# A change to a kernel

A Trainium2 kernel in raw Bass. Each change is traced through the code before it is run; then its result is given, and at the end why.

## The inputs

The reference program's inputs, by name, type and shape:

~~~text
L0_attn_x: float32 [1, 1024, 256]
L0_attn_w_qkv: float32 [256, 768]
L0_attn_w_out: float32 [256, 256]
L0_attn_decay_param: float32 [16]
L0_ffn_router_w: float32 [8, 256]
L0_ffn_w_gate_up: float32 [8, 256, 1024]
L0_ffn_w_down: float32 [8, 512, 256]
L0_ffn_shared_gate_up: float32 [256, 1024]
L0_ffn_shared_down: float32 [512, 256]
~~~

## The kernel

This version passes the check below. Parts that the changes do not touch are left out, as marked.

~~~python
from contextlib import ExitStack
import concourse.bass as bass
from concourse import mybir
ALU = mybir.AluOpType
ACT = mybir.ActivationFunctionType
AX = mybir.AxisListType
F32 = mybir.dt.float32
F32R = mybir.dt.float32r
BF16 = mybir.dt.bfloat16
I32 = mybir.dt.int32
P = 128
HEADS = 16
EPS_LN = 1e-5
EPS_DEN = 1e-6
SLOTS = 144
SQ = 32
NSQ = (SLOTS + SQ - 1) // SQ
WARM = 12
STRIP = 32
POOL_SCALED = 3
def build(nc, x, w_qkv, w_out, decay_param, router_w, w_gate_up, w_down, shared_gate_up, shared_down, out):
    _, T, D = x.shape
    E, _, F2 = w_gate_up.shape
    F = F2 // 2
    NT = T // P
    KC = D // P
    FC = F // P
    NH = T // 512
    TH = NT // NH
    HC = HEADS // KC
    HD = D // HEADS
    TILES = (T + E * (SLOTS - 1)) // SLOTS
    STEPS = (T - 1) // SLOTS
    ROWS = (TILES + 2) * SLOTS + NSQ * SQ
    x_rows = x.rearrange("a (i p) d -> p (a i) d", p=P)
    out_rows = out.rearrange("a (i p) d -> p (a i) d", p=P)
    sorted_rows = nc.dram_tensor("sorted_rows", (ROWS, D), F32, kind="Internal").ap()
    with ExitStack() as ctx:
        def sb(name, shape, dt):
            return ctx.enter_context(nc.sbuf_tensor(name, shape, dt))
        def sem(name):
            return ctx.enter_context(nc.semaphore(name))
        ident = sb("ident", [P, P], F32)
        before = sb("before", [P, P], BF16)
        ones = sb("ones", [P, P], BF16)
        nothing = sb("nothing", [P, P], BF16)
        eps = sb("eps", [P, 1], F32)
        root_eps = sb("root_eps", [P, 1], F32)
        head_of = sb("head_of", [P, P // HC, HC], F32)
        head_row = sb("head_row", [P, P], F32R)
        low_row4 = sb("low_row4", [P, P // STRIP], F32)
        low_row = sb("low_row", [P, 1], F32)
        high_row = sb("high_row", [P, 1], F32)
        spread = sb("spread", [HEADS, KC, P], F32)
        em = sb("em", [P, E], F32)
        em_int = sb("em_int", [P, E], I32)
        steps_int = sb("steps_int", [P, E, STEPS + 1], I32)
        steps = sb("steps", [P, E, STEPS + 1], F32)
        restart = sb("restart", [P, E, NT], F32)
        ones8 = sb("ones8", [P, E], F32)
        ZK = 16
        ZW = ROWS * D // P // ZK
        zeros = sb("zeros", [P, ZW], F32)
        x_sb = sb("x_sb", [P, NT, D], F32)
        xn = sb("xn", [P, NT, D], F32)
        bn = sb("bn", [P, NT, 6], F32)
        mv = sb("mv", [P, NT, 2], F32)
        ve = sb("ve", [P, NT], F32)
        sd = sb("sd", [P, NT], F32)
        rs = sb("rs", [P, NT], F32)
        rt = sb("rt", [P, NT], F32)
        rstd = sb("rstd", [P, NT], F32)
        shift = sb("shift", [P, NT], F32)
        xT_hi = sb("xT_hi", [P, KC, T], F32R)
        xT_lo = sb("xT_lo", [P, KC, T], F32R)
        xT_raw = sb("xT_raw", [P, KC, T], F32)
        router = sb("router", [E, D], F32)
        rT = sb("rT", [P, KC, STRIP], F32)
# ... lines 79 to 100 left out
        gone = sb("gone", [P, NT], F32)
        gate = sb("gate", [P, NT], F32)
        wqkv = sb("wqkv", [P, KC, 3 * D], F32)
        wqkv_hi = sb("wqkv_hi", [P, KC, 3 * D], F32R)
# ... lines 105 to 110 left out
        decay = sb("decay", [P, KC], F32)
        ez = sb("ez", [P, 2, 512], F32)
        rz = sb("rz", [P, 2, 512], F32)
        q_sb = sb("q_sb", [P, KC, T], F32)
        ksum = sb("ksum", [P, KC, T], F32)
        kvsum = sb("kvsum", [P, KC, T], F32)
        att_hi = sb("att_hi", [P, KC, T], F32R)
        att_lo = sb("att_lo", [P, KC, T], F32R)
        sgu = sb("sgu", [P, KC, F2], F32)
        sgu_hi = sb("sgu_hi", [P, KC, F2], F32R)
        sgu_lo = sb("sgu_lo", [P, KC, F2], F32R)
        sdn = sb("sdn", [P, FC, D], F32)
        hT_hi = [sb(f"hT_hi{n}", [P, FC, 512], F32R) for n in range(NH)]
        hT_lo = [sb(f"hT_lo{n}", [P, FC, 512], F32R) for n in range(NH)]
        gu = [sb(f"gu{p}", [P, KC, F2], F32) for p in range(2)]
        dn = [sb(f"dn{p}", [P, FC, D], F32) for p in range(2)]
        xgT = sb("xgT", [P, KC, NSQ * SQ], F32)
        yrow = sb("yrow", [P, 3, NSQ, SQ * KC], F32)
        gu_of = [gu[0][:, :, :], gu[1][:, :, :], xT_raw[:, :, :]]
        dn_of = [dn[0][:, :, :], dn[1][:, :, :], ez[:, :, :].rearrange("p b t -> p (b t)").rearrange("p (f d) -> p f d", f=FC)]
        early = wqkv[:, :, :].rearrange("p c n -> p (c n)")
        xg = early[:, 0:NSQ * SQ * KC].rearrange("p (j f) -> p j f", j=NSQ)
        hr = early[:, 2 * D:2 * D + FC * SLOTS].rearrange("p (f s) -> p f s", f=FC)
        lrow = early[:, 0:512]
        second_hi = wqkv_hi[:, :, :].rearrange("p c n -> p (c n)")
        second_lo = wqkv_lo[:, :, :].rearrange("p c n -> p (c n)")
        sdn_hi = second_hi[:, 0:FC * D].rearrange("p (f d) -> p f d", f=FC)
        sdn_lo = second_lo[:, 0:FC * D].rearrange("p (f d) -> p f d", f=FC)
        wout_hi = second_hi[:, FC * D:(FC + KC) * D].rearrange("p (c d) -> p c d", c=KC)
        wout_lo = second_lo[:, FC * D:(FC + KC) * D].rearrange("p (c d) -> p c d", c=KC)
        h_sb = sgu[:, 0, :].rearrange("p (b t) -> p b t", b=2)
        den_h = sgu[:, 1, 0:512]
# ... lines 143 to 145 left out
        def silu_of(k):
            return (act_sb if k == LAST else silu_early)[:, k % 2, :]
        y_tok = q_sb[:, :, :].rearrange("p c (j d) -> p (c j) d", d=D)
        ps = ctx.enter_context(nc.psum_tensor("ps", [P, 8, 512], F32))
        LROW = 4
        ROUTE = 5
# ... lines 152 to 156 left out
        s_x = [sem(f"s_x{n}") for n in range(TH // 2, 2 * NH)]
        s_router = sem("s_router")
        s_dec = sem("s_dec")
        s_wk = sem("s_wk")
        s_wv = sem("s_wv")
        s_wq = sem("s_wq")
        s_wout = sem("s_wout")
        s_sgu = sem("s_sgu")
        s_sdn = sem("s_sdn")
        s_gu = [sem(f"s_gu{p}") for p in range(3)]
        s_dn = [sem(f"s_dn{p}") for p in range(3)]
        s_zero = sem("s_zero")
        s_const = sem("s_const")
        s_var = sem("s_var")
        s_sd = sem("s_sd")
        s_rstd = sem("s_rstd")
        s_xn = sem("s_xn")
        s_xna = sem("s_xna")
        s_xT = sem("s_xT")
        s_rT = sem("s_rT")
        s_rhi = sem("s_rhi")
# ... lines 178 to 185 left out
        s_logit = sem("s_logit")
        s_top = sem("s_top")
        s_gexp = sem("s_gexp")
        s_chosen = sem("s_chosen")
        s_rank = sem("s_rank")
        s_slot = sem("s_slot")
        s_plan = sem("s_plan")
        s_xs = sem("s_xs")
        s_xsp = sem("s_xsp")
        s_scatter = sem("s_scatter")
        s_whk = sem("s_whk")
        s_whq = sem("s_whq")
        s_whv = sem("s_whv")
        s_wlk = sem("s_wlk")
        s_wlv = sem("s_wlv")
        s_wlq = sem("s_wlq")
        s_dece = sem("s_dece")
        s_dech = sem("s_dech")
        s_decay = sem("s_decay")
# ... lines 205 to 227 left out
        s_phi = sem("s_phi")
        s_plo = sem("s_plo")
# ... lines 230 to 237 left out
        s_gup = sem("s_gup")
        s_silu = sem("s_silu")
        s_hr = sem("s_hr")
        s_down = sem("s_down")
        s_yrow = sem("s_yrow")
        s_ystore = [sem(f"s_ystore{b}") for b in range(2)]
# ... lines 244 to 256 left out
        block = ctx.enter_context(nc.Block())
        gu_dram = w_gate_up.rearrange("e (p c) n -> e p c n", c=KC)
        dn_dram = w_down.rearrange("e (c p) n -> e p c n", p=P)
        LAST = NH * FC - 1
        gate_bank = [5, 0, 2, 5, 0, 2, 4, 2]
        DEN = 6
        HROW = 6
        spread_bank = [0, 1, 4, 7]
        att_of_bank = {0: 1, 1: 2, 4: 3, 7: 4}
        rden_hi = att_hi[:, 0, 0:512]
        rden_split = att_lo[:, 0, 0:512]
        GATE = (0, 2, 4)
        UP = (1, 3, 7)
        PARTS = ((0, 1), (2,), (3,))
        SILU_AT = ((0, 0), (1, 0), (1, SLOTS))
        bank_user = {3: 0, 4: 1, 5: 2, 6: 3}
        def three(o, w_hi, w_lo, m_hi, m_lo, start, stop):
            nc.tensor.matmul(o, w_hi, m_hi, start=start, stop=False)
            nc.tensor.matmul(o, w_hi, m_lo, start=False, stop=False)
            return nc.tensor.matmul(o, w_lo, m_hi, start=False, stop=stop)
        def silu_part(h):
            row, col = SILU_AT[h]
            return act_sb[:, row, col:col + len(PARTS[h]) * SLOTS]
        def row_store(eng, t, b, q, s_store):
            rows = sorted_rows[bass.ds(t * (NSQ * SQ) - NSQ * SQ, NSQ * SQ), q * SQ * KC:(q + 1) * SQ * KC]
            eng.dma_start(rows.rearrange("(j p) f -> p j f", p=SQ), yrow[q * SQ:(q + 1) * SQ, b, :, :]).then_inc(s_store, 16)
        @block.sync
        def _(sp):
            def x_load(n):
                two = slice(2 * n, 2 * n + 2)
                sp.dma_start(x_sb[:, two, :], x_rows[:, two, :]).then_inc(s_x[n - TH // 2], 16)
            def w_load(j, s_w):
                cols = slice(j * D, (j + 1) * D)
                sp.dma_start(wqkv[:, :, cols], w_qkv.rearrange("(c p) n -> p c n", p=P)[:, :, cols]).then_inc(s_w, 16)
            for i in range(0, TH, 2):
                sp.dma_start(x_sb[:, i, :], x_rows[:, i, :]).then_inc(s_xt[i], 16)
            w_load(1, s_wk)
            sp.wait_ge(s_xt[TH - 2], 16)
            sp.wait_ge(s_xt[TH - 1], 16)
            w_load(2, s_wv)
            x_load(2)
            x_load(3)
            w_load(0, s_wq)
            sp.wait_ge(s_wq, 16)
            sp.dma_start(sgu[:, :, :], shared_gate_up.rearrange("(c p) n -> p c n", p=P)).then_inc(s_sgu, 16)
            sp.wait_ge(s_const, 1)
            sp.dma_start(sorted_rows.rearrange("r d -> (r d)").rearrange("(p k w) -> p k w", p=P, k=ZK),
                         zeros[:, :].unsqueeze(1).broadcast_to([P, ZK, ZW])).then_inc(s_zero, 16)
            sp.dma_start(sdn[:, :, :], shared_down.rearrange("(c p) n -> p c n", p=P)).then_inc(s_sdn, 16)
            sp.dma_start(wout[:, :, :], w_out.rearrange("(c p) n -> p c n", p=P)).then_inc(s_wout, 16)
            def expert_load(e):
                sp.dma_start(gu_of[e][:, :, :], gu_dram[e]).then_inc(s_gu[e], 16)
                sp.dma_start(dn_of[e][:, :, :], dn_dram[e]).then_inc(s_dn[e], 16)
            for e in range(2):
                expert_load(e)
            ends = []
            def sorted_load(first, s_load):
                for q in range(P // SQ):
                    rows = sorted_rows[bass.ds(first, NSQ * SQ), q * SQ * KC:(q + 1) * SQ * KC]
                    sp.dma_start(xg[q * SQ:(q + 1) * SQ, :, :], rows.rearrange("(j p) f -> p j f", p=SQ)).then_inc(s_load, 16)
            def rows_of(e):
                ends.append(sp.value_load(plan[0:1, e:e + 1], min_val=e + 1, max_val=TILES))
                with sp.Fori(ends[e - 1] if e else 0, ends[e]) as t:
                    sp.wait_ge(s_xgc, t + 2)
                    sorted_load(t * SLOTS + 3 * SLOTS, s_xg)
            def refill(e):
                p = e % 3
                rows_of(e)
                done = ends[e]
                sp.wait_ge(s_gup, 3 * done)
                sp.dma_start(gu_of[p][:, :, :], gu_dram[e + 3]).then_inc(s_gu[p], 16)
                sp.wait_ge(s_down, done)
                sp.dma_start(dn_of[p][:, :, :], dn_dram[e + 3]).then_inc(s_dn[p], 16)
            sp.wait_ge(s_scatter, 16 * NT)
            sp.wait_ge(s_wlk, 1)
            sp.wait_ge(s_wlv, 1)
            sp.wait_ge(s_wlq, 1)
            sorted_load(SLOTS, s_xg0)
            sp.wait_ge(s_lrow, 1)
            sp.wait_ge(s_q, 2 * NH)
            expert_load(2)
            sp.wait_ge(s_plan, 1)
            sp.wait_ge(s_xgc, 1)
            sorted_load(2 * SLOTS, s_xg)
            for e in range(E - 3):
                refill(e)
            for e in range(E - 3, E):
                rows_of(e)
            sp.wait_ge(s_lastrow, 1)
            for q in range(2):
                row_store(sp, ends[7], 1, q, s_ylast_sp)
            sp.wait_ge(s_xg, 64 * ends[7] + 64)
            for i in range(1, NT, 2):
                sp.wait_ge(s_fin, i + 1)
                sp.dma_start(out_rows[:, i, :], x_sb[:, i, :]).then_inc(s_out, 16)
            sp.wait_ge(s_out, 16 * NT)
        @block.gpsimd
        def _(pool):
            pool.memset(eps[:, :], EPS_LN)
            pool.memset(zeros[:, :], 0.0).then_inc(s_const, 1)
            pool.memset(ident[:, :], 0.0).then_inc(s_const, 1)
            pool.memset(ones[:, :], 1.0).then_inc(s_const, 1)
            pool.memset(nothing[:, :], 0.0)
            pool.memset(head_of[:, :, :], 1.0).then_inc(s_const, 1)
            pool.memset(spread[:, :, :], 1.0).then_inc(s_const, 1)
            pool.memset(rT[:, :, :], 0.0).then_inc(s_rclear, 1)
            pool.wait_ge(s_const, 5)
            pool.affine_select(out=ident[:, :], in_=ident[:, :], compare_op=ALU.not_equal, fill=1.0,
                               base=0, pattern=[[-1, P]], channel_multiplier=1).then_inc(s_const, 1)
# ... lines 366 to 389 left out
            pool.tensor_copy(steps[:, :, 1:], steps_int[:, :, 1:]).then_inc(s_const, 1)
            pool.memset(steps[:, :, 0:1], -1.0).then_inc(s_const, 1)
            pool.memset(low_row4[:, :], 1.0).then_inc(s_const, 1)
            pool.wait_ge(s_const, 20)
            pool.affine_select(out=low_row4[:, :], in_=low_row4[:, :], compare_op=ALU.is_ge, fill=0.0,
                               base=-HC, pattern=[[-STRIP, P // STRIP]], channel_multiplier=1).then_inc(s_const, 1)
            pool.wait_ge(s_const, 21)
            pool.affine_select(out=low_row4[:, :], in_=low_row4[:, :], compare_op=ALU.is_ge, fill=0.0,
                               base=2 * HC - 1, pattern=[[STRIP, P // STRIP]], channel_multiplier=-1).then_inc(s_const, 1)
            pool.wait_ge(s_whq, 1)
            pool.tensor_tensor(wqkv_lo[:, :, 0:D], wqkv[:, :, 0:D], wqkv_hi[:, :, 0:D].bitcast(F32), ALU.subtract).then_inc(s_wlq, 1)
            pool.wait_ge(s_xlo, KC + 1)
            pool.tensor_tensor(xT_raw[:, 0, 512:], xT_hi[:, 0, 512:].bitcast(F32), xT_lo[:, 0, 512:].bitcast(F32), ALU.add).then_inc(s_xraw_pool, 1)
            pool.wait_ge(s_xT, NH * KC)
            pool.wait_ge(s_slot, 1)
            for i in range(POOL_SCALED):
                pool.tensor_scalar(xn[:, i, :], xn[:, i, :], gate[:, i:i + 1], None, ALU.mult).then_inc(s_xsp, 1)
            pool.wait_ge(s_zero, 16)
            for i in range(NT):
                if i < POOL_SCALED:
                    pool.wait_ge(s_xsp, i + 1)
                else:
                    pool.wait_ge(s_xs, i + 1 - POOL_SCALED)
                pool.indirect_dma_start(sorted_rows, bass.IndirectOffsetOnAxis(ap=slot_row[:, i:i + 1], axis=0),
                                        xn[:, i, :], None).then_inc(s_scatter, 16)
            pool.wait_ge(s_plan, 1)
            total = pool.value_load(plan[0:1, E - 1:E], min_val=E, max_val=TILES)
            for t in range(1, E - 1):
                pool.wait_ge(s_yrow, t + 1)
                for q in range(P // SQ):
                    row_store(pool, t, (t - 1) % 2, q, s_ystore[(t - 1) % 2])
            with pool.Fori(E - 1, total) as t:
                pool.wait_ge(s_yrow, t + 1)
                for q in range(P // SQ):
# ... lines 424 to 432 left out
            for i in range(NT):
                pool.indirect_dma_start(y_tok[:, i, :], None, sorted_rows,
                                        bass.IndirectOffsetOnAxis(ap=done_row[:, i:i + 1], axis=0)).then_inc(s_gather[i], 16)
            for i in range(NT):
                pool.wait_ge(s_gather[i], 16)
        @block.scalar
        def _(act):
            A = nc.scalar.activation
            def norm(n):
                act.wait_ge(s_rstd, n + 1)
                for i in range(n * TH + 3, (n + 1) * TH):
                    A(xn[:, i, :], x_sb[:, i, :], ACT.Identity, scale=rstd[:, i:i + 1], bias=shift[:, i:i + 1]).then_inc(s_xna, 1)
            def x_hi(n):
                for c in range(KC):
                    act.wait_ge(s_xT, n * KC + c + 1)
                    A(xT_hi[:, c, n * 512:(n + 1) * 512], ps[:, 4 + c, :], ACT.Copy).then_inc(s_xhi, 1)
# ... lines 449 to 454 left out
            act.wait_ge(s_var, 1)
            A(sd[:, 0:TH], mv[:, 0:TH, 1], ACT.Sqrt, bias=eps[:, 0:1]).then_inc(s_sd, 1)
            act.wait_ge(s_wk, 16)
            A(wqkv_hi[:, :, D:2 * D], wqkv[:, :, D:2 * D], ACT.Copy).then_inc(s_whk, 1)
# ... lines 459 to 469 left out
            for c in range(KC):
                act.wait_ge(s_xlo, c + 1)
                A(xT_raw[:, c, 0:512], ps[:, 4 + c, :], ACT.Copy).then_inc(s_xraw_act, 1)
            act.wait_ge(s_var, 2)
            A(sd[:, TH:NT], mv[:, TH:NT, 1], ACT.Sqrt, bias=eps[:, 0:1]).then_inc(s_sd, 1)
            act.wait_ge(s_dec, 16)
            A(dec_e[:, :], dec_in[:, :], ACT.Exp, scale=-1.0).then_inc(s_dece, 1)
            norm(1)
            x_hi(1)
            def scale_tokens(tiles):
                act.wait_ge(s_slot, 1)
                for i in tiles:
                    A(xn[:, i, :], xn[:, i, :], ACT.Identity, scale=gate[:, i:i + 1]).then_inc(s_xs, 1)
            for a in range(2 * NH):
                for j, t in ((0, 3 * a), (1, 3 * a + 2)):
# ... lines 485 to 488 left out
                    act.wait_ge(s_relu, 2 * a + j + 1)
                    A(ez[:, j, :], rz[:, j, :], ACT.Exp, scale=-1.0).then_inc(s_er, 1)
                    if t in (2, 5):
                        c = t // 3
# ... lines 493 to 505 left out
            def hidden_hi(k):
                act.wait_ge(s_sh, k + 1)
                A(hT_hi[k // FC][:, k % FC, :], h_sb[:, k % 2, :], ACT.Copy).then_inc(s_shh, 1)
            def gate_silu(k):
                act.wait_ge(s_sg, 2 * k + 1)
                if k >= 2:
                    act.wait_ge(s_sh, k - 1)
                A(silu_of(k), ps[:, gate_bank[k], :], ACT.Silu).then_inc(s_ss, 1)
            act.wait_ge(s_plan, 1)
            for k in range(LAST):
                gate_silu(k)
                if k == 0:
                    total = act.value_load(plan[0:1, E - 1:E], min_val=E, max_val=TILES)
                if k == FC - 1:
                    act.wait_ge(s_sdn, 16)
                    A(sdn_hi, sdn[:, :, :], ACT.Copy).then_inc(s_phi, 1)
                if k == FC:
                    act.wait_ge(s_wout, 16)
                    A(wout_hi, wout[:, :, :], ACT.Copy).then_inc(s_phi, 1)
                if k >= 1:
                    hidden_hi(k - 1)
                if k == FC + 1:
                    act.wait_ge(s_den, 1)
                    A(den_h, ps[:, DEN, :], ACT.Copy).then_inc(s_denc, 1)
            def expert_tile(t):
                for h in range(3):
                    act.wait_ge(s_gup, 3 * t + (h + 1))
                    A(silu_part(h), ps[:, GATE[h], 0:len(PARTS[h]) * SLOTS], ACT.Silu).then_inc(s_silu, 1)
            hidden_hi(LAST - 1)
            expert_tile(0)
            expert_tile(1)
            expert_tile(2)
            expert_tile(3)
            expert_tile(4)
            act.wait_ge(s_rden, 4)
            A(rden_hi, rden, ACT.Identity, scale=high_row[:, 0:1]).then_inc(s_rhigh, 1)
            expert_tile(5)
            expert_tile(6)
            with act.Fori(E - 1, total) as t:
                expert_tile(t)
            def attention_hi(g):
                c, cols = g % KC, slice(g // KC * 512, (g // KC + 1) * 512)
                act.wait_ge(s_att, g + 1)
                A(att_hi[:, c, cols], kvsum[:, c, cols], ACT.Copy).then_inc(s_atth, 1)
            act.wait_ge(s_lastrow, 1)
            for q in range(2, P // SQ):
# ... lines 552 to 562 left out
        def _(dve):
            steps_done = [0]
            def mark(ins):
                steps_done[0] += 1
                ins.then_inc(s_dve, 1)
                return steps_done[0]
            def need(step):
                dve.wait_ge(s_dve, step)
            def link(ins):
                need(mark(ins))
            V = nc.vector
            def statistics(i):
                if i < TH:
                    dve.wait_ge(s_xt[i], 16)
                elif i % 2 == 0:
                    dve.wait_ge(s_x[(i - TH) // 2], 16)
                return V.bn_stats(bn[:, i, :], x_sb[:, i, :])
            def aggregate(i):
                return V.bn_aggr(mv[:, i, :], bn[:, i, :])
            def variances(n, tiles):
                for i in tiles:
                    ins = aggregate(i)
                ins.then_inc(s_var, 1)
                dve.wait_ge(s_var, n + 1)
                h = slice(n * TH, (n + 1) * TH)
                V.tensor_scalar(ve[:, h], mv[:, h, 1], EPS_LN, None, ALU.add)
            def normalise(n):
                h = slice(n * TH, (n + 1) * TH)
                dve.wait_ge(s_sd, n + 1)
                link(V.reciprocal(rs[:, h], sd[:, h]))
                link(V.scalar_tensor_tensor(rt[:, h], rs[:, h], -0.5, rs[:, h], ALU.mult, ALU.mult))
                link(V.tensor_tensor(rt[:, h], rt[:, h], ve[:, h], ALU.mult))
                link(V.scalar_tensor_tensor(rstd[:, h], rt[:, h], 1.5, rs[:, h], ALU.add, ALU.mult))
                V.scalar_tensor_tensor(shift[:, h], mv[:, h, 0], -1.0, rstd[:, h], ALU.mult, ALU.mult).then_inc(s_rstd, 1)
                for i in range(n * TH, n * TH + 3):
                    V.tensor_scalar(xn[:, i, :], x_sb[:, i, :], mv[:, i, 0:1], rstd[:, i:i + 1], ALU.subtract, ALU.mult).then_inc(s_xn, 1)
            def x_lo(n):
                cols = slice(n * 512, (n + 1) * 512)
                for c in range(KC):
                    dve.wait_ge(s_xhi, 2 * n + c + 1)
                    V.tensor_tensor(xT_lo[:, c, cols], ps[:, 4 + c, :], xT_hi[:, c, cols].bitcast(F32), ALU.subtract).then_inc(s_xlo, 1)
            def w_lo(j):
                cols = slice(j * D, (j + 1) * D)
                return V.tensor_tensor(wqkv_lo[:, :, cols], wqkv[:, :, cols], wqkv_hi[:, :, cols].bitcast(F32), ALU.subtract)
            em_b = em[:, :].unsqueeze(2).broadcast_to([P, E, NT])
            flat = "p e i -> p (e i)"
            def choose():
                dve.wait_ge(s_logit, 1)
                link(V.tensor_reduce(logits[:, :, :], logit_ps, AX.X, ALU.add))
                V.tensor_reduce(top[:, :], logits[:, :, :].rearrange("p e i -> p i e"), AX.X, ALU.max).then_inc(s_top, 1)
                dve.wait_ge(s_top, 1)
                link(V.tensor_tensor(is_top[:, :, :], logits[:, :, :], top[:, :].unsqueeze(1).broadcast_to([P, E, NT]), ALU.is_equal))
                dve.wait_ge(s_const, 18)
                link(V.tensor_tensor(cand[:, :, :], is_top[:, :, :], em_b, ALU.mult))
                link(V.tensor_reduce(first[:, :], cand[:, :, :].rearrange("p e i -> p i e"), AX.X, ALU.min))
                V.tensor_tensor(chosen[:, :, :], em_b, first[:, :].unsqueeze(1).broadcast_to([P, E, NT]), ALU.is_equal).then_inc(s_chosen, 1)
            def place():
                dve.wait_ge(s_rank, 1)
# ... lines 621 to 637 left out
                link(V.tensor_reduce(slot[:, :], pos[:, :, :].rearrange("p e i -> p i e"), AX.X, ALU.add))
                V.tensor_scalar(slot_row[:, :], slot[:, :], float(SLOTS), None, ALU.add).then_inc(s_slot, 1)
                V.tensor_copy(plan[:, :], tiles_upto[0:1, :]).then_inc(s_plan, 1)
            for i in range(TH):
# ... lines 642 to 662 left out
            x_lo(1)
            V.tensor_copy(xT_raw[:, 1, 512:], ps[:, 5, :]).then_inc(s_xraw_dve, 1)
            def half(a):
                return a % 2, slice(a // 2 * 512, (a // 2 + 1) * 512)
            def k_scan(a):
                c, cols = half(a)
                dve.wait_ge(s_kv, a + 1)
                dve.wait_ge(s_decay, 1)
                if a >= KC:
                    dve.wait_ge(s_ks, a - KC + 1)
                V.tensor_tensor_scan(ksum[:, c, cols], decay[:, c:c + 1].broadcast_to([P, 512]), ksum[:, c, cols],
                                     ksum[:, c, cols.start - 1:cols.start] if a >= KC else 0.0, ALU.mult, ALU.add).then_inc(s_ks, 1)
            def weight_lo(h):
                dve.wait_ge(s_shi, h + 1)
                V.tensor_tensor(sgu_lo[:, h, :], sgu[:, h, :], sgu_hi[:, h, :].bitcast(F32), ALU.subtract).then_inc(s_slo, 1)
            for a in range(2 * NH):
                c, cols = half(a)
                dve.wait_ge(s_er, 2 * a + 1)
                V.scalar_tensor_tensor(ksum[:, c, cols], ps[:, qkv_bank[3 * a], :], 1.0, ez[:, 0, :], ALU.add, ALU.max).then_inc(s_k, 1)
                dve.wait_ge(s_qkv, 3 * a + 2)
                dve.wait_ge(s_k, a + 1)
                V.tensor_tensor(kvsum[:, c, cols], ksum[:, c, cols], ps[:, qkv_bank[3 * a + 1], :], ALU.mult).then_inc(s_kv, 1)
                if a == 2 * NH - 1:
                    k_scan(0)
                if a == 1:
                    place()
                dve.wait_ge(s_er, 2 * a + 2)
                V.scalar_tensor_tensor(q_sb[:, c, cols], ps[:, qkv_bank[3 * a + 2], :], 1.0, ez[:, 1, :], ALU.add, ALU.max).then_inc(s_q, 1)
                if a == 0:
                    weight_lo(0)
# ... lines 693 to 696 left out
            def kv_scan(a):
                c, cols = half(a)
                dve.wait_ge(s_kv, a + 1)
                if a >= KC:
                    dve.wait_ge(s_kvs, a - KC + 1)
                V.tensor_tensor_scan(kvsum[:, c, cols], decay[:, c:c + 1].broadcast_to([P, 512]), kvsum[:, c, cols],
                                     kvsum[:, c, cols.start - 1:cols.start] if a >= KC else 0.0, ALU.mult, ALU.add).then_inc(s_kvs, 1)
            def q_ksum(a):
                c, cols = half(a)
                dve.wait_ge(s_ks, 2 * NH)
                dve.wait_ge(s_q, a + 1)
                V.tensor_tensor(ksum[:, c, cols], q_sb[:, c, cols], ksum[:, c, cols], ALU.mult).then_inc(s_qk, 1)
            def hidden_lo(k):
                dve.wait_ge(s_shh, k + 1)
                V.tensor_tensor(hT_lo[k // FC][:, k % FC, :], h_sb[:, k % 2, :], hT_hi[k // FC][:, k % FC, :].bitcast(F32), ALU.subtract).then_inc(s_shl, 1)
            def hidden(k):
                dve.wait_ge(s_ss, k + 1)
                dve.wait_ge(s_sg, 2 * k + 2)
                if k >= 2:
                    dve.wait_ge(s_shl, k - 1)
                V.tensor_tensor(h_sb[:, k % 2, :], silu_of(k), ps[:, gate_bank[k] + 1, :], ALU.mult).then_inc(s_sh, 1)
            def sorted_in():
                V.transpose(xgT[:, :, :], xg.rearrange("p j (f c) -> p c j f", c=KC)).then_inc(s_xgc, 1)
# ... lines 720 to 736 left out
            def rows_out(t, b, s_done):
                dve.wait_ge(s_down, t)
                V.transpose(yrow[:, b, :, :].rearrange("p j (f c) -> p c j f", c=KC), ps[:, 5:7, 0:NSQ * SQ]).then_inc(s_done, 1)
            def expert_part(t, h):
                f, width = PARTS[h][0], len(PARTS[h])
                dve.wait_ge(s_silu, 3 * t + (h + 1))
                V.tensor_tensor(hr[:, f:f + width, :].rearrange("p f s -> p (f s)"), silu_part(h),
                                ps[:, UP[h], 0:width * SLOTS], ALU.mult).then_inc(s_hr, 1)
            def expert_tile(t):
                expert_part(t, 0)
                expert_part(t, 1)
                dve.wait_ge(s_xg, 64 * t + 64)
                dve.wait_ge(s_gup, 3 * t + 3)
                sorted_in()
                expert_part(t, 2)
            def head_reciprocals(part):
                cols = slice(part * P, (part + 1) * P)
                V.reciprocal(rden[:, cols], den_h[:, cols]).then_inc(s_rden, 1)
            def attention(g):
                c, cols = g % KC, slice(g // KC * 512, (g // KC + 1) * 512)
                dve.wait_ge(s_spread, g + 1)
                dve.wait_ge(s_qkv_sum, KC)
                V.tensor_tensor(kvsum[:, c, cols], kvsum[:, c, cols], ps[:, spread_bank[g], :], ALU.mult).then_inc(s_att, 1)
            def attention_lo(g):
                c, cols = g % KC, slice(g // KC * 512, (g // KC + 1) * 512)
                dve.wait_ge(s_spread, NH * KC)
                dve.wait_ge(s_atth, g + 1)
                V.tensor_tensor(att_lo[:, c, cols], kvsum[:, c, cols], att_hi[:, c, cols].bitcast(F32), ALU.subtract).then_inc(s_attl, 1)
            def first_tile(t):
                if t >= 3:
                    dve.wait_ge(s_ystore[(t - 1) % 2], 64 * ((t - 1) // 2))
                if t:
                    rows_out(t, (t - 1) % 2, s_yrow)
                expert_tile(t)
            first_tile(0)
            dve.wait_ge(s_denc, 1)
            link(V.tensor_scalar(den_h, den_h, EPS_DEN, None, ALU.max))
            kv_scan(0)
            kv_scan(1)
            first_tile(1)
            kv_scan(2)
            kv_scan(3)
            first_tile(2)
            head_reciprocals(0)
            dve.wait_ge(s_phi, 2)
            V.tensor_tensor(sdn_lo, sdn[:, :, :], sdn_hi.bitcast(F32), ALU.subtract).then_inc(s_plo, 1)
            first_tile(3)
            head_reciprocals(1)
            head_reciprocals(2)
            dve.wait_ge(s_const, 22)
            link(V.tensor_reduce(low_row[:, :], low_row4[:, :], AX.X, ALU.add))
            link(V.tensor_scalar(high_row[:, :], low_row[:, :], -2.0, 1.0, ALU.mult, ALU.add))
            V.tensor_tensor(wout_lo, wout[:, :, :], wout_hi.bitcast(F32), ALU.subtract).then_inc(s_plo, 1)
            first_tile(4)
            head_reciprocals(3)
            dve.wait_ge(s_bounds, 2)
            link(V.tensor_tensor(past[:, :, :], slot[:, :].unsqueeze(2).broadcast_to([P, NT, TILES - 1]),
                                 bounds[:, :].unsqueeze(1).broadcast_to([P, NT, TILES - 1]), ALU.is_ge))
            link(V.tensor_reduce(tile_at[:, :], past[:, :, :], AX.X, ALU.add))
            link(V.scalar_tensor_tensor(done_at[:, :], tile_at[:, :], float(NSQ * SQ - SLOTS), slot[:, :], ALU.mult, ALU.add))
            V.tensor_copy(done_row[:, :], done_at[:, :]).then_inc(s_done_row, 1)
            for c in range(KC):
                dve.wait_ge(s_kvs, 2 * NH)
                V.tensor_tensor(kvsum[:, c, :], q_sb[:, c, :], kvsum[:, c, :], ALU.mult).then_inc(s_qkv_sum, 1)
            first_tile(5)
            dve.wait_ge(s_rhigh, 1)
            V.scalar_tensor_tensor(rden_split, rden, low_row[:, 0:1], rden_hi.bitcast(F32), ALU.mult, ALU.add).then_inc(s_rsplit, 1)
            first_tile(6)
            with dve.Fori(E - 1, total) as t:
                dve.wait_ge(s_yfree, t - (E - 2))
                rows_out(t, 2, s_yrow)
                expert_tile(t)
            dve.wait_ge(s_ystore[1], 64 * ((E - 2) // 2))
            rows_out(total, 1, s_lastrow)
            attention(0)
            attention(1)
            attention(2)
# ... lines 814 to 818 left out
            def rows_add(i):
                dve.wait_ge(s_gather[i], 16)
                V.tensor_tensor(x_sb[:, i, :], x_sb[:, i, :], y_tok[:, i, :], ALU.add).then_inc(s_sum, 1)
            def dense_add(i):
                dve.wait_ge(s_acc, i + 1)
                dve.wait_ge(s_sum, i + 1)
                V.tensor_tensor(x_sb[:, i, :], x_sb[:, i, :], ps[:, i, 0:D], ALU.add).then_inc(s_fin, 1)
# ... lines 826 to 830 left out
        def _(pe):
            mm = nc.tensor.matmul
            tr = nc.tensor.transpose
            def transpose_tokens(n):
                if n:
                    pe.wait_ge(s_xraw_act, KC)
                for c in range(KC):
                    for j in (0, 3, 1, 2):
                        if c == 0:
                            if j == 3:
                                pe.wait_ge(s_xna, n + 1)
                            else:
                                pe.wait_ge(s_xn, 3 * n + j + 1)
                        ins = tr(ps[:, 4 + c, j * P:(j + 1) * P], xn[:, n * TH + j, c * P:(c + 1) * P], ident[:, :])
                    ins.then_inc(s_xT, 1)
            def router_logits():
                pe.wait_ge(s_rhi, 1)
                pe.wait_ge(s_xraw_pool, 1)
                pe.wait_ge(s_xraw_dve, 1)
                for g in range(NH * KC):
                    n, c = g // KC, g % KC
                    ins = mm(ps[g * STRIP:(g + 1) * STRIP, LROW, :], rT[:, c, :], xT_raw[:, c, n * 512:(n + 1) * 512], start=True, stop=True)
                ins.then_inc(s_lrow, 1)
            def transpose_logits():
                pe.wait_ge(s_lcopy, 1)
                out_of = ps[:, ROUTE, :].rearrange("p (n j r) -> p j n r", n=NH, j=TH)
                for j in range(TH):
                    ins = tr(out_of[:, j], lrow[:, j * P:(j + 1) * P], ident[:, :])
                ins.then_inc(s_logit, 1)
            def ranks():
                pe.wait_ge(s_dech, 1)
                pe.wait_ge(s_chosen, 1)
                for c in range(KC):
                    mm(ps[:, ROUTE, 256 + c:257 + c], spread[:, c, :], dec_h[:, :], start=True, stop=True)
                pick = chosen[:, :, :].rearrange("p e i -> p (e i)")
                mm(rank_ps, before[:, :], pick, start=True, stop=True)
                mm(count_ps, ones[:, :], pick, start=True, stop=True).then_inc(s_rank, 1)
# ... lines 868 to 889 left out
                def hi_hi():
                    for kc in range(KC):
                        mm(o, wqkv_hi[:, kc, cols], xT_hi[:, kc, rows], start=(kc == 0), stop=False)
                def hi_lo(last):
                    for kc in range(KC):
                        if t == 0:
                            pe.wait_ge(s_xlo, kc + 1)
                        ins = mm(o, wqkv_hi[:, kc, cols], xT_lo[:, kc, rows], start=False, stop=last and kc == KC - 1)
                    return ins
                def lo_hi(last):
                    if t < 3:
                        pe.wait_ge((s_wlk, s_wlv, s_wlq)[t], 1)
                    for kc in range(KC):
                        ins = mm(o, wqkv_lo[:, kc, cols], xT_hi[:, kc, rows], start=False, stop=last and kc == KC - 1)
                    return ins
# ... lines 905 to 939 left out
            def head_sums():
                pe.wait_ge(s_qk, NH * KC)
                pe.wait_ge(s_sh, FC)
                for g in range(NH * KC):
                    n, c = g // KC, g % KC
                    ins = mm(ps[g * STRIP:(g + 1) * STRIP, DEN, :], head_of[:, 0:STRIP // HC, :].rearrange("p b h -> p (b h)"),
                             ksum[:, c, n * 512:(n + 1) * 512], start=True, stop=True)
                ins.then_inc(s_den, 1)
            def spread_reciprocals():
                pe.wait_ge(s_rsplit, 1)
                pe.wait_ge(s_hrowc, 1)
                for g in range(NH * KC):
                    rows = slice(g * STRIP, g * STRIP + 2 * HC)
                    mm(ps[:, spread_bank[g], :], head_row[rows, :], rden_split[rows, :], start=True, stop=True).then_inc(s_spread, 1)
# ... lines 954 to 969 left out
            for t in range(7, 12):
                qkv_tile(t)
            ends = []
            def read_end():
                e = len(ends)
                ends.append(pe.value_load(plan[0:1, e:e + 1], min_val=e + 1, max_val=TILES))
            pe.wait_ge(s_plan, 1)
            for k in range(LAST):
                for u in range(2):
                    shared_tile(k, u)
                    if len(ends) < E:
                        read_end()
                if k == FC + 1:
                    head_sums()
            pe.wait_ge(s_sh, LAST - 1)
            for e in range(E):
                p = e % 3
                pe.wait_ge(s_gu[p], 16 * (e // 3) + 16)
                with pe.Fori(ends[e - 1] if e else 0, ends[e]) as t:
                    pe.wait_ge(s_xgc, t + 1)
                    for h in range(3):
                        if e == 0 and h == 2:
                            pe.wait_ge(s_denc, 1)
                            pe.wait_ge(s_sh, LAST)
                        for u in range(2):
                            for j, f in enumerate(PARTS[h]):
                                for kc in range(KC):
                                    col = u * F + f * P
                                    ins = mm(ps[:, (GATE, UP)[u][h], j * SLOTS:(j + 1) * SLOTS],
                                             gu_of[p][:, kc, col:col + P], xgT[:, kc, 0:SLOTS], start=(kc == 0), stop=(kc == KC - 1))
                        ins.then_inc(s_gup, 1)
                    pe.wait_ge(s_yrow, t + 1)
                    pe.wait_ge(s_dn[p], 16 * (e // 3) + 16)
                    for h in range(3):
                        pe.wait_ge(s_hr, 3 * t + (h + 1))
                        for c in range(KC):
                            for f in PARTS[h]:
                                ins = mm(ps[:, 5 + c, 0:SLOTS], dn_of[p][:, f, :].rearrange("p (m c) -> p c m", c=KC)[:, c, :], hr[:, f, :],
                                         start=(f == 0), stop=(f == FC - 1))
                    ins.then_inc(s_down, 1)
            total = ends[E - 1]
            def shared_down(i, fs):
                n, rows = i // TH, slice(i % TH * P, (i % TH + 1) * P)
                for f in fs:
                    three(ps[:, i, 0:D], hT_hi[n][:, f, rows], hT_lo[n][:, f, rows], sdn_hi[:, f, :], sdn_lo[:, f, :], f == 0, False)
            def attention_out(i):
                rows = slice(i * P, (i + 1) * P)
                for c in range(KC):
                    ins = three(ps[:, i, 0:D], att_hi[:, c, rows], att_lo[:, c, rows], wout_hi[:, c, :], wout_lo[:, c, :], False, c == KC - 1)
                ins.then_inc(s_acc, 1)
            pe.wait_ge(s_silu, 3 * total)
# ... lines 1021 to 1025 left out
            pe.wait_ge(s_shl, LAST)
            pe.wait_ge(s_plo, 1)
            for i in range(NT):
                if i in att_of_bank:
                    pe.wait_ge(s_att, att_of_bank[i])
                if i == 2:
                    pe.wait_ge(s_sh, NH * FC)
                if i == 4:
                    pe.wait_ge(s_shl, NH * FC)
                if i == 5:
                    pe.wait_ge(s_lastrow, 1)
                shared_down(i, range(FC))
            pe.wait_ge(s_plo, 2)
            pe.wait_ge(s_attl, NH * KC)
            for i in range(NT):
                attention_out(i)
_INS = ['L0_attn_x', 'L0_attn_w_qkv', 'L0_attn_w_out', 'L0_attn_decay_param', 'L0_ffn_router_w', 'L0_ffn_w_gate_up',
        'L0_ffn_w_down', 'L0_ffn_shared_gate_up', 'L0_ffn_shared_down']
_OUTS = [((1, 1024, 256), 'float32')]
def kernel(**inputs):
# ... lines 1046 to 1051 left out
    for name in _INS:
        a = _np.ascontiguousarray(inputs[name])
        arrays[f"in_{name}_dram"] = a
        args.append(nc.dram_tensor(f"in_{name}_dram", a.shape, _mybir.dt.from_np(a.dtype), kind="ExternalInput").ap())
    for i, (shape, dtype) in enumerate(_OUTS):
        dt = _mybir.dt.from_np(_np.dtype(dtype))
        args.append(nc.dram_tensor(f"out_{i}_dram", shape, dt, kind="ExternalOutput").ap())
# ... lines 1059 to 1062 left out
~~~

## The check

Each version is built for the chip and then run in the instruction-level simulator with its race detector on. The run must end, and the outputs must be finite and agree with the reference within bounds. A version can fail by a data race, a semaphore race, a deadlock, NaN or inf, wrong values, a read of memory that it has not written, or a refusal by the build. The simulator fills memory that was never written with NaN and refuses most reads of bytes that still belong to an earlier tile.

## Change 1, to the kernel above

~~~diff
--- before.py
+++ after.py
@@ -58,9 +58,8 @@
         steps = sb("steps", [P, E, STEPS + 1], F32)
         restart = sb("restart", [P, E, NT], F32)
         ones8 = sb("ones8", [P, E], F32)
-        ZK = 16
+        ZK = 4
         ZW = ROWS * D // P // ZK
-        zeros = sb("zeros", [P, ZW], F32)
         x_sb = sb("x_sb", [P, NT, D], F32)
         xn = sb("xn", [P, NT, D], F32)
         bn = sb("bn", [P, NT, 6], F32)
@@ -126,8 +125,11 @@
         dn = [sb(f"dn{p}", [P, FC, D], F32) for p in range(2)]
         xgT = sb("xgT", [P, KC, NSQ * SQ], F32)
         yrow = sb("yrow", [P, 3, NSQ, SQ * KC], F32)
-        gu_of = [gu[0][:, :, :], gu[1][:, :, :], xT_raw[:, :, :]]
-        dn_of = [dn[0][:, :, :], dn[1][:, :, :], ez[:, :, :].rearrange("p b t -> p (b t)").rearrange("p (f d) -> p f d", f=FC)]
+        BUFS = 4
+        gu_of = [gu[0][:, :, :], gu[1][:, :, :], xT_raw[:, :, :],
+                 xn[:, :, :].rearrange("p i d -> p (i d)").rearrange("p (c n) -> p c n", c=KC)]
+        dn_of = [dn[0][:, :, :], dn[1][:, :, :], ez[:, :, :].rearrange("p b t -> p (b t)").rearrange("p (f d) -> p f d", f=FC),
+                 sdn[:, :, :]]
         early = wqkv[:, :, :].rearrange("p c n -> p (c n)")
         xg = early[:, 0:NSQ * SQ * KC].rearrange("p (j f) -> p j f", j=NSQ)
         hr = early[:, 2 * D:2 * D + FC * SLOTS].rearrange("p (f s) -> p f s", f=FC)
@@ -163,8 +165,9 @@
         s_wout = sem("s_wout")
         s_sgu = sem("s_sgu")
         s_sdn = sem("s_sdn")
-        s_gu = [sem(f"s_gu{p}") for p in range(3)]
-        s_dn = [sem(f"s_dn{p}") for p in range(3)]
+        s_gu = [sem(f"s_gu{p}") for p in range(BUFS)]
+        s_dn = [sem(f"s_dn{p}") for p in range(BUFS)]
+        s_zeros = sem("s_zeros")
         s_zero = sem("s_zero")
         s_const = sem("s_const")
         s_var = sem("s_var")
@@ -192,7 +195,7 @@
         s_plan = sem("s_plan")
         s_xs = sem("s_xs")
         s_xsp = sem("s_xsp")
-        s_scatter = sem("s_scatter")
+        s_scatter = [sem("s_scatter_early"), sem("s_scatter_late")]
         s_whk = sem("s_whk")
         s_whq = sem("s_whq")
         s_whv = sem("s_whv")
@@ -263,6 +266,7 @@
         HROW = 6
         spread_bank = [0, 1, 4, 7]
         att_of_bank = {0: 1, 1: 2, 4: 3, 7: 4}
+        zeros = att_lo[:, :, :].rearrange("p c t -> p (c t)")[:, 0:ZW].bitcast(F32)
         rden_hi = att_hi[:, 0, 0:512]
         rden_split = att_lo[:, 0, 0:512]
         GATE = (0, 2, 4)
@@ -299,14 +303,23 @@
             w_load(0, s_wq)
             sp.wait_ge(s_wq, 16)
             sp.dma_start(sgu[:, :, :], shared_gate_up.rearrange("(c p) n -> p c n", p=P)).then_inc(s_sgu, 16)
-            sp.wait_ge(s_const, 1)
+            sp.wait_ge(s_zeros, 1)
             sp.dma_start(sorted_rows.rearrange("r d -> (r d)").rearrange("(p k w) -> p k w", p=P, k=ZK),
                          zeros[:, :].unsqueeze(1).broadcast_to([P, ZK, ZW])).then_inc(s_zero, 16)
             sp.dma_start(sdn[:, :, :], shared_down.rearrange("(c p) n -> p c n", p=P)).then_inc(s_sdn, 16)
             sp.dma_start(wout[:, :, :], w_out.rearrange("(c p) n -> p c n", p=P)).then_inc(s_wout, 16)
+            def gu_load(e, c):
+                if e >= BUFS:
+                    sp.wait_ge(s_gup, 3 * ends[e - BUFS])
+                sp.dma_start(gu_of[e % BUFS][:, c, :], gu_dram[e][:, c, :]).then_inc(s_gu[e % BUFS], 16)
+            def dn_load(e):
+                if e >= BUFS:
+                    sp.wait_ge(s_down, ends[e - BUFS])
+                sp.dma_start(dn_of[e % BUFS][:, :, :], dn_dram[e]).then_inc(s_dn[e % BUFS], 16)
             def expert_load(e):
-                sp.dma_start(gu_of[e][:, :, :], gu_dram[e]).then_inc(s_gu[e], 16)
-                sp.dma_start(dn_of[e][:, :, :], dn_dram[e]).then_inc(s_dn[e], 16)
+                for c in range(KC):
+                    gu_load(e, c)
+                dn_load(e)
             for e in range(2):
                 expert_load(e)
             ends = []
@@ -319,15 +332,8 @@
                 with sp.Fori(ends[e - 1] if e else 0, ends[e]) as t:
                     sp.wait_ge(s_xgc, t + 2)
                     sorted_load(t * SLOTS + 3 * SLOTS, s_xg)
-            def refill(e):
-                p = e % 3
-                rows_of(e)
-                done = ends[e]
-                sp.wait_ge(s_gup, 3 * done)
-                sp.dma_start(gu_of[p][:, :, :], gu_dram[e + 3]).then_inc(s_gu[p], 16)
-                sp.wait_ge(s_down, done)
-                sp.dma_start(dn_of[p][:, :, :], dn_dram[e + 3]).then_inc(s_dn[p], 16)
-            sp.wait_ge(s_scatter, 16 * NT)
+            sp.wait_ge(s_scatter[0], 16 * (NT - 2))
+            sp.wait_ge(s_scatter[1], 32)
             sp.wait_ge(s_wlk, 1)
             sp.wait_ge(s_wlv, 1)
             sp.wait_ge(s_wlq, 1)
@@ -338,10 +344,30 @@
             sp.wait_ge(s_plan, 1)
             sp.wait_ge(s_xgc, 1)
             sorted_load(2 * SLOTS, s_xg)
-            for e in range(E - 3):
-                refill(e)
-            for e in range(E - 3, E):
-                rows_of(e)
+            for c in range(KC):
+                gu_load(3, c)
+            rows_of(0)
+            sp.wait_ge(s_plo, 1)
+            dn_load(3)
+            gu_load(4, 0)
+            gu_load(4, 1)
+            rows_of(1)
+            dn_load(4)
+            gu_load(5, 0)
+            rows_of(2)
+            gu_load(5, 1)
+            dn_load(5)
+            rows_of(3)
+            gu_load(6, 0)
+            gu_load(6, 1)
+            dn_load(6)
+            rows_of(4)
+            gu_load(7, 0)
+            gu_load(7, 1)
+            rows_of(5)
+            dn_load(7)
+            rows_of(6)
+            rows_of(7)
             sp.wait_ge(s_lastrow, 1)
             for q in range(2):
                 row_store(sp, ends[7], 1, q, s_ylast_sp)
@@ -352,8 +378,7 @@
             sp.wait_ge(s_out, 16 * NT)
         @block.gpsimd
         def _(pool):
-            pool.memset(eps[:, :], EPS_LN)
-            pool.memset(zeros[:, :], 0.0).then_inc(s_const, 1)
+            pool.memset(eps[:, :], EPS_LN).then_inc(s_const, 1)
             pool.memset(ident[:, :], 0.0).then_inc(s_const, 1)
             pool.memset(ones[:, :], 1.0).then_inc(s_const, 1)
             pool.memset(nothing[:, :], 0.0)
@@ -396,22 +421,22 @@
             pool.wait_ge(s_const, 21)
             pool.affine_select(out=low_row4[:, :], in_=low_row4[:, :], compare_op=ALU.is_ge, fill=0.0,
                                base=2 * HC - 1, pattern=[[STRIP, P // STRIP]], channel_multiplier=-1).then_inc(s_const, 1)
+            pool.memset(zeros[:, :], 0.0).then_inc(s_zeros, 1)
             pool.wait_ge(s_whq, 1)
             pool.tensor_tensor(wqkv_lo[:, :, 0:D], wqkv[:, :, 0:D], wqkv_hi[:, :, 0:D].bitcast(F32), ALU.subtract).then_inc(s_wlq, 1)
             pool.wait_ge(s_xlo, KC + 1)
             pool.tensor_tensor(xT_raw[:, 0, 512:], xT_hi[:, 0, 512:].bitcast(F32), xT_lo[:, 0, 512:].bitcast(F32), ALU.add).then_inc(s_xraw_pool, 1)
             pool.wait_ge(s_xT, NH * KC)
             pool.wait_ge(s_slot, 1)
-            for i in range(POOL_SCALED):
-                pool.tensor_scalar(xn[:, i, :], xn[:, i, :], gate[:, i:i + 1], None, ALU.mult).then_inc(s_xsp, 1)
             pool.wait_ge(s_zero, 16)
             for i in range(NT):
                 if i < POOL_SCALED:
+                    pool.tensor_scalar(xn[:, i, :], xn[:, i, :], gate[:, i:i + 1], None, ALU.mult).then_inc(s_xsp, 1)
                     pool.wait_ge(s_xsp, i + 1)
                 else:
                     pool.wait_ge(s_xs, i + 1 - POOL_SCALED)
                 pool.indirect_dma_start(sorted_rows, bass.IndirectOffsetOnAxis(ap=slot_row[:, i:i + 1], axis=0),
-                                        xn[:, i, :], None).then_inc(s_scatter, 16)
+                                        xn[:, i, :], None).then_inc(s_scatter[i >= NT - 2], 16)
             pool.wait_ge(s_plan, 1)
             total = pool.value_load(plan[0:1, E - 1:E], min_val=E, max_val=TILES)
             for t in range(1, E - 1):
@@ -537,9 +562,9 @@
             expert_tile(2)
             expert_tile(3)
             expert_tile(4)
+            expert_tile(5)
             act.wait_ge(s_rden, 4)
             A(rden_hi, rden, ACT.Identity, scale=high_row[:, 0:1]).then_inc(s_rhigh, 1)
-            expert_tile(5)
             expert_tile(6)
             with act.Fori(E - 1, total) as t:
                 expert_tile(t)
@@ -745,10 +770,10 @@
             def expert_tile(t):
                 expert_part(t, 0)
                 expert_part(t, 1)
+                expert_part(t, 2)
                 dve.wait_ge(s_xg, 64 * t + 64)
                 dve.wait_ge(s_gup, 3 * t + 3)
                 sorted_in()
-                expert_part(t, 2)
             def head_reciprocals(part):
                 cols = slice(part * P, (part + 1) * P)
                 V.reciprocal(rden[:, cols], den_h[:, cols]).then_inc(s_rden, 1)
@@ -771,23 +796,23 @@
             first_tile(0)
             dve.wait_ge(s_denc, 1)
             link(V.tensor_scalar(den_h, den_h, EPS_DEN, None, ALU.max))
+            dve.wait_ge(s_phi, 2)
+            V.tensor_tensor(sdn_lo, sdn[:, :, :], sdn_hi.bitcast(F32), ALU.subtract).then_inc(s_plo, 1)
+            first_tile(1)
             kv_scan(0)
             kv_scan(1)
-            first_tile(1)
+            first_tile(2)
             kv_scan(2)
             kv_scan(3)
-            first_tile(2)
+            first_tile(3)
             head_reciprocals(0)
-            dve.wait_ge(s_phi, 2)
-            V.tensor_tensor(sdn_lo, sdn[:, :, :], sdn_hi.bitcast(F32), ALU.subtract).then_inc(s_plo, 1)
-            first_tile(3)
             head_reciprocals(1)
-            head_reciprocals(2)
             dve.wait_ge(s_const, 22)
             link(V.tensor_reduce(low_row[:, :], low_row4[:, :], AX.X, ALU.add))
             link(V.tensor_scalar(high_row[:, :], low_row[:, :], -2.0, 1.0, ALU.mult, ALU.add))
             V.tensor_tensor(wout_lo, wout[:, :, :], wout_hi.bitcast(F32), ALU.subtract).then_inc(s_plo, 1)
             first_tile(4)
+            head_reciprocals(2)
             head_reciprocals(3)
             dve.wait_ge(s_bounds, 2)
             link(V.tensor_tensor(past[:, :, :], slot[:, :].unsqueeze(2).broadcast_to([P, NT, TILES - 1]),
@@ -795,13 +820,13 @@
             link(V.tensor_reduce(tile_at[:, :], past[:, :, :], AX.X, ALU.add))
             link(V.scalar_tensor_tensor(done_at[:, :], tile_at[:, :], float(NSQ * SQ - SLOTS), slot[:, :], ALU.mult, ALU.add))
             V.tensor_copy(done_row[:, :], done_at[:, :]).then_inc(s_done_row, 1)
+            first_tile(5)
             for c in range(KC):
                 dve.wait_ge(s_kvs, 2 * NH)
                 V.tensor_tensor(kvsum[:, c, :], q_sb[:, c, :], kvsum[:, c, :], ALU.mult).then_inc(s_qkv_sum, 1)
-            first_tile(5)
+            first_tile(6)
             dve.wait_ge(s_rhigh, 1)
             V.scalar_tensor_tensor(rden_split, rden, low_row[:, 0:1], rden_hi.bitcast(F32), ALU.mult, ALU.add).then_inc(s_rsplit, 1)
-            first_tile(6)
             with dve.Fori(E - 1, total) as t:
                 dve.wait_ge(s_yfree, t - (E - 2))
                 rows_out(t, 2, s_yrow)
@@ -983,8 +1008,8 @@
                     head_sums()
             pe.wait_ge(s_sh, LAST - 1)
             for e in range(E):
-                p = e % 3
-                pe.wait_ge(s_gu[p], 16 * (e // 3) + 16)
+                p = e % BUFS
+                pe.wait_ge(s_gu[p], 16 * KC * (e // BUFS + 1))
                 with pe.Fori(ends[e - 1] if e else 0, ends[e]) as t:
                     pe.wait_ge(s_xgc, t + 1)
                     for h in range(3):
@@ -999,7 +1024,7 @@
                                              gu_of[p][:, kc, col:col + P], xgT[:, kc, 0:SLOTS], start=(kc == 0), stop=(kc == KC - 1))
                         ins.then_inc(s_gup, 1)
                     pe.wait_ge(s_yrow, t + 1)
-                    pe.wait_ge(s_dn[p], 16 * (e // 3) + 16)
+                    pe.wait_ge(s_dn[p], 16 * (e // BUFS + 1))
                     for h in range(3):
                         pe.wait_ge(s_hr, 3 * t + (h + 1))
                         for c in range(KC):
~~~

### Trace

Step 1. The hunks, in order.
- `ZK` goes from 16 to 4 and the `zeros` tensor is removed.
- `gu_of` and `dn_of` gain a fourth entry, `xn` and `sdn`. `BUFS = 4`.
- `s_gu` and `s_dn` grow to four, `s_zeros` is new, and `s_scatter` becomes a pair.
- `zeros` becomes a float32 view of `att_lo`.
- SP's zero store waits on `s_zeros`. `gu_load`/`dn_load` replace `refill`, gate/up loads are halved per `c`, and the refill order is written out.
- Pool: `eps` takes the increment of the old `zeros` memset, the new memset follows the constants, and scaling is interleaved with the scatters.
- ScalarE: `expert_tile(5)` precedes `rden_hi`.
- VectorE: part 2 precedes `sorted_in`; `sdn_lo`, the scans, the reciprocals, `qkv_sum` and `rden_split` move.
- PE: indices use `BUFS`, and `s_gu` is awaited at multiples of 32.

Step 2. Sizes. T=1024 and E=8 give TILES = (1024+8*143)//144 = 15, NSQ = 5 and ROWS = 17*144+160 = 2608. ZW = 2608*256/128/4 = 1304 elements, and 128*4*1304 = 667648 = 2608*256, so the DRAM view is covered exactly. `att_lo` has 2*1024 = 2048 elements per partition, so the slice fits. `xn` has 8*256 = 2048 elements, as [2, 1024]. `xT_raw` as a weight buffer gives F2=1024, FC=4, so `sdn` [128,4,256] matches `dn`. SBUF use falls. Four more semaphores are added to a total that is not fully printed.

Step 3. Does anything touch `att_lo` while the zero store reads it? Pool writes it, then `.then_inc(s_zeros, 1)`, and SP waits `s_zeros` 1 before the DMA. The DMA source is bitcast to F32 and the destination is F32, so no cast falls on an SP queue. The first later writer is `rden_split` on VectorE. Pool waits `s_zero` 16 before any scatter, SP waits for the scatters before `sorted_load`, and VectorE reaches the tiles through those rows. The write is after the read by that chain. Pool's memset needs only its constant chain (partly left out) and no later SP load, so no cycle appears there.

Step 4. `s_const` count: the old `zeros` memset gave one increment and the `eps` memset now gives it. The first five are `eps`, `ident`, `ones`, `head_of`, `spread`, so `pool.wait_ge(s_const, 5)` is met, and 18, 20, 21 and 22 keep their meaning.

Step 5. Scatter. i=0: `tensor_scalar` raises `s_xsp` to 1, Pool waits 1, and the DMA is issued. i=2 waits 3; i=3 waits `s_xs` 1; i=7 waits `s_xs` 5. i=0..5 raise `s_scatter[0]` to 96 and i=6,7 raise `s_scatter[1]` to 32. SP waits `16 * (NT - 2)` = 96 and 32, the full counts, so no partial DMA count satisfies them. The zero store is still awaited ahead of the first scatter.

Step 6. Is `xn` free when expert 3's weights arrive? `gu_load(3, c)` has no wait of its own, as 3 < BUFS. It stands after both scatter waits in SP's stream, and a scatter's full count means its source was read. The scaling writes are awaited before each scatter. The PE transposes are awaited by Pool through `s_xT`. No printed later line reads `xn`. The definitions in lines 143 to 145, `rden` among them, are left out.

Step 7. Is `sdn` free for `dn_load(3)`? Its readers are `A(sdn_hi, sdn...)` on ScalarE and `V.tensor_tensor(sdn_lo, sdn...)`. The latter waits `s_phi` 2, covering the former, and gives the first `s_plo`; `wout_lo` comes later on the same engine. SP has `sp.wait_ge(s_plo, 1)`. `shared_down` reads only the hi and lo copies.
The early `sdn_lo` overwrites part of `wqkv_lo`. It stands after `first_tile(0)`, whose silu came from PE matmuls issued after every `qkv_tile`; PE matmuls complete in program order, so those reads are over.

Step 8. Does SP deadlock? With every expert at one tile, ends = 1..8. `rows_of(0)` waits `s_xgc` 2, from tile 0's `sorted_in`, which needs `s_xg` 64 (the load at `2 * SLOTS`) and `s_gup` 3. Then `s_plo` 1 follows tile 0 on VectorE and needs nothing further from SP. `gu_load(4, ...)` waits `s_gup` 3, already reached. `rows_of(1)` waits `s_xgc` 3, needing expert 1, loaded earlier. `dn_load(4)` waits `s_down` 1, already awaited by `rows_out(1)`. Middle: `dn_load(6)` waits `s_down` ends[2] = 3 after `rows_of(3)`, and tile 3's `rows_out` needed that value. Expert 4's weights are all issued before `rows_of(2)`, expert 5's before `rows_of(3)`, expert 6's before `rows_of(4)`, expert 7's before `rows_of(6)`. Each `ends[e - BUFS]` is appended before use. Expert 7's own tiles wait on loads issued two loops earlier. Larger tile counts only lengthen the loops.

Step 9. Can `s_gu[p]` or `s_dn[p]` be met by the wrong increments? e=0..3 wait 32 and e=4..7 wait 64 on `s_gu`: both halves in full. The second round's first half cannot start before `s_gup` 3*ends[e-4], which follows PE's first wait and its last reads of that buffer. `s_dn` goes 16, then 32; PE repeats the 16 wait per tile, and the refill waits `s_down` of the last of those tiles. Both semaphores and both overwrites are ordered.

Step 10. Part 2 ahead of `sorted_in`. Tile 0: part 2 waits `s_silu` 3, needing `s_gup` 3, which `sorted_in` required anyway; ScalarE's silu depends only on `s_gup` and its own queue. PE's third part waits `s_denc` and `s_sh` LAST; the LAST hidden tile's placement is partly left out, but `s_gup` 3 was demanded at an equivalent point. `xgT` is still rewritten after `s_gup` 3t+3. PE's down matmuls write banks 5 and 6 while part 2 reads bank 7. PE's next tile follows `s_hr` 3t+3, so banks 1, 3 and 7 are not rewritten under a read.

Step 11. Output rows share `sorted_rows` with the inputs. The store at t writes rows below 160t; when it is released, loads up to tile t have been consumed by `sorted_in`. The pending load starts at 144(t+2), an overlap only for t > 18, and TILES is 15.

Step 12. ScalarE and VectorE cross waits. `s_rden` reaches 4 before `first_tile(5)`; ScalarE asks for it after `expert_tile(5)` and before `expert_tile(6)`. VectorE asks `s_rhigh` only after `first_tile(6)`, so there is no cycle. `high_row` is linked before `head_reciprocals(2)`, hence before `s_rden` 4. The scans finish before `qkv_sum`, which waits `s_kvs` 4. `qkv_sum` still precedes `first_tile(6)`, so its `q_sb` reads precede tile 6's `s_yrow`, which Pool awaits long before gathering into `y_tok`. `rden_split` is issued before the loop, ahead of `spread_reciprocals`' `s_rsplit` wait.

Step 13. Weighing. No fault was found. The riskiest new access is the load of expert 3's down weights into `sdn`, closed by `sp.wait_ge(s_plo, 1)`; next is `xn` as a weight buffer, closed by the two `s_scatter` waits. The residual doubt is the unprinted aliases. The forecast is that the version should pass.

Verdict before the run: it passes the check (chance of passing: 82 in 100).

### Result

The version passed the check.

## Why change 1 passed

A near version produced NaN or inf:

~~~text
NonfiniteError: sorted_rows has 512 nan elements, 5%
~~~

From that version to this one (the hunks that bear on the fault; 12 others are left out):

~~~diff
--- before.py
+++ after.py
@@ -59,5 +59,6 @@
         restart = sb("restart", [P, E, NT], F32)
         ones8 = sb("ones8", [P, E], F32)
-        spare = sb("spare", [P, 1], F32)
+        ZK = 4
+        ZW = ROWS * D // P // ZK
         x_sb = sb("x_sb", [P, NT, D], F32)
         xn = sb("xn", [P, NT, D], F32)
@@ -162,6 +166,8 @@
         s_sgu = sem("s_sgu")
         s_sdn = sem("s_sdn")
-        s_gu = [sem(f"s_gu{p}") for p in range(3)]
-        s_dn = [sem(f"s_dn{p}") for p in range(3)]
+        s_gu = [sem(f"s_gu{p}") for p in range(BUFS)]
+        s_dn = [sem(f"s_dn{p}") for p in range(BUFS)]
+        s_zeros = sem("s_zeros")
+        s_zero = sem("s_zero")
         s_const = sem("s_const")
         s_var = sem("s_var")
@@ -261,4 +267,5 @@
         spread_bank = [0, 1, 4, 7]
         att_of_bank = {0: 1, 1: 2, 4: 3, 7: 4}
+        zeros = att_lo[:, :, :].rearrange("p c t -> p (c t)")[:, 0:ZW].bitcast(F32)
         rden_hi = att_hi[:, 0, 0:512]
         rden_split = att_lo[:, 0, 0:512]
@@ -297,9 +304,21 @@
             sp.wait_ge(s_wq, 16)
             sp.dma_start(sgu[:, :, :], shared_gate_up.rearrange("(c p) n -> p c n", p=P)).then_inc(s_sgu, 16)
+            sp.wait_ge(s_zeros, 1)
+            sp.dma_start(sorted_rows.rearrange("r d -> (r d)").rearrange("(p k w) -> p k w", p=P, k=ZK),
+                         zeros[:, :].unsqueeze(1).broadcast_to([P, ZK, ZW])).then_inc(s_zero, 16)
             sp.dma_start(sdn[:, :, :], shared_down.rearrange("(c p) n -> p c n", p=P)).then_inc(s_sdn, 16)
             sp.dma_start(wout[:, :, :], w_out.rearrange("(c p) n -> p c n", p=P)).then_inc(s_wout, 16)
+            def gu_load(e, c):
+                if e >= BUFS:
+                    sp.wait_ge(s_gup, 3 * ends[e - BUFS])
+                sp.dma_start(gu_of[e % BUFS][:, c, :], gu_dram[e][:, c, :]).then_inc(s_gu[e % BUFS], 16)
+            def dn_load(e):
+                if e >= BUFS:
+                    sp.wait_ge(s_down, ends[e - BUFS])
+                sp.dma_start(dn_of[e % BUFS][:, :, :], dn_dram[e]).then_inc(s_dn[e % BUFS], 16)
             def expert_load(e):
-                sp.dma_start(gu_of[e][:, :, :], gu_dram[e]).then_inc(s_gu[e], 16)
-                sp.dma_start(dn_of[e][:, :, :], dn_dram[e]).then_inc(s_dn[e], 16)
+                for c in range(KC):
+                    gu_load(e, c)
+                dn_load(e)
             for e in range(2):
                 expert_load(e)
@@ -391,4 +422,5 @@
             pool.affine_select(out=low_row4[:, :], in_=low_row4[:, :], compare_op=ALU.is_ge, fill=0.0,
                                base=2 * HC - 1, pattern=[[STRIP, P // STRIP]], channel_multiplier=-1).then_inc(s_const, 1)
+            pool.memset(zeros[:, :], 0.0).then_inc(s_zeros, 1)
             pool.wait_ge(s_whq, 1)
             pool.tensor_tensor(wqkv_lo[:, :, 0:D], wqkv[:, :, 0:D], wqkv_hi[:, :, 0:D].bitcast(F32), ALU.subtract).then_inc(s_wlq, 1)
@@ -397,4 +429,5 @@
             pool.wait_ge(s_xT, NH * KC)
             pool.wait_ge(s_slot, 1)
+            pool.wait_ge(s_zero, 16)
             for i in range(NT):
                 if i < POOL_SCALED:
~~~

Scatters write only rows that a token claims, yet `sorted_load` reads `NSQ * SQ` = 160 consecutive rows, padding included. What keeps those reads defined is SP's store of `zeros` into all 2608 rows of `sorted_rows`. Its source is a view of `att_lo`, filled by `pool.memset(zeros[:, :], 0.0).then_inc(s_zeros, 1)`. `pool.wait_ge(s_zero, 16)` holds every scatter until the store has landed, and SP's waits on both `s_scatter` semaphores hold the first load behind the scatters. 16 is the full DMA count that the Trainium skill requires before data counts as landed.

The near version has no `zeros`, no store and no wait. One load piece is 160 rows by `SQ * KC` = 64 elements, 10240 in all; 512 NaN elements are 5% of that, likely eight unclaimed rows in one window. The message names the tensor, not the load.

The deciding rule comes from the check: memory never written is NaN. On a chip (not run) each padding row is its own column in the expert matmuls, and only `done_row` rows are gathered, so stale finite or NaN padding likely stays out of the output.

The trace in hindsight. Steps 2, 3 and 5 decided it: the store covers 667648 elements, its source is filled first, and "The zero store is still awaited ahead of the first scatter". They did not say why padding must be defined, and step 13 ranked `sdn` as riskiest instead.

Step 8 is false in "Expert 7's own tiles wait on loads issued two loops earlier": that fits the gate/up halves, but `dn_load(7)` comes after `rows_of(5)`, with only `rows_of(6)` between it and `rows_of(7)`. No deadlock follows.

Step 6 left `rden`'s definition open, step 10 the last hidden tile's placement, and step 2 the unprinted semaphores. The pass settles these for the simulator only.

To carry over. When a change moves or drops the clearing of a scratch buffer that is scattered into sparsely and then loaded in fixed windows, check that some write covers every row of the window, and that full-count waits order it before the scatters and the loads.
